# A change to a kernel

A Trainium2 kernel in raw Bass. Each change is traced through the code before it is run; then its result is given, and at the end why.

## The inputs

The reference program's inputs, by name, type and shape:

~~~text
x: float32 [8, 256, 128]
ctx_1024: float32 [8, 256, 128]
g_xattn: float32 [2]
g_ffn: float32 [2]
L0_xattn_igate_w: float32 [8, 384]
L0_xattn_igate_b: float32 [8]
L0_xattn_fgate_w: float32 [8, 384]
L0_xattn_fgate_b: float32 [8]
L0_xattn_ln_scale: float32 [128]
L0_ffn_gate_w: float32 [128, 8]
L0_ffn_w1: float32 [8, 128, 512]
L0_ffn_w3: float32 [8, 128, 512]
L0_ffn_w2: float32 [8, 512, 128]
L1_xattn_Wq: float32 [128, 128]
L1_xattn_bq: float32 [128]
L1_xattn_Wk: float32 [128, 128]
L1_xattn_bk: float32 [128]
L1_xattn_Wv: float32 [128, 128]
L1_xattn_bv: float32 [128]
L1_xattn_We: float32 [8, 128, 128]
L1_xattn_be: float32 [8, 128]
L1_xattn_Wo: float32 [128, 128]
L1_xattn_bo: float32 [128]
L1_ffn_router_weight: float32 [16, 128]
L1_ffn_e_bias: float32 [16]
L1_ffn_gate_w: float32 [16, 64, 128]
L1_ffn_up_w: float32 [16, 64, 128]
L1_ffn_down_w: float32 [16, 128, 64]
L1_ffn_sh_gate_w: float32 [128, 128]
L1_ffn_sh_up_w: float32 [128, 128]
L1_ffn_sh_down_w: float32 [128, 128]
~~~

## The kernel

This version passes the check below. Parts that the changes do not touch are left out, as marked.

~~~python
from contextlib import ExitStack
import concourse.bass as bass
from concourse import mybir
P = 128
B, S, D = 8, 256, 128
T = B * S
NT = T // P
CH = S // P
H0, DH0 = 8, 16
VW = DH0 + 1
BH = B * H0
E0, F0 = 8, 512
FC0 = F0 // P
NBLK = (2 * T + E0 * (P - 1)) // P
NBLK += NBLK % 2
H1, DH1 = 16, 8
HG, HJ = 4, 4
ST = P // HJ
NU = 2 * CH * HG
SM = 3 * DH1
EO = 8
E1, I1, K1 = 16, 64, 4
# ... lines 23 to 25 left out
TT = 512
LN_EPS = 1e-5
NORM_EPS = 1e-6
NEG = -1.0e30
LOWEST = -3.0e38
ALU = mybir.AluOpType
ACT = mybir.ActivationFunctionType
AX = mybir.AxisListType
# ... lines 34 to 37 left out
U32 = mybir.dt.uint32
def layout(widths):
    at, out = 0, {}
    for name, w in widths:
        out[name] = (at, at + w)
        at += w
    return out, at
CONST, NCONST = layout([
    ("ident", P), ("future", P), ("before", P), ("of_seq", B), ("neg_of_head", H0),
    ("of_head", H0), ("quarter_of_head", H0), ("quarter_block", H0 * VW), ("block_start", NT),
    ("not_first", P), ("block_index", NBLK * E0), ("rev8", E0), ("rev16", E1),
    ("query_lo", 1), ("key_lo", 1), ("expert_cols", (FC1 - 1) * P),
])
PARAM, NPARAM = layout([
    ("gwq", 2 * H0), ("gwk", 2 * H0), ("gwv", 2 * H0), ("gate_b", 2), ("ln_scale", D), ("gates", 4),
    ("router0", E0), ("router1", E1), ("e_bias", E1), ("bq", HG), ("bk", HG), ("bv", D),
    ("wv", D), ("wo", D), ("be", EO), ("bo", D),
])
def rd(ap):
    return ap.bitcast(F32R)
class Chain:
    def __init__(self, eng, sem):
        self.eng, self.sem, self.base, self.n, self.turn, self.per = eng, sem, 0, 0, None, 0
    def enter(self, turn, per):
        self.base, self.n, self.turn, self.per = self.base + self.n, 0, turn, per
    def leave(self, turns):
        assert self.n == self.per, (self.n, self.per)
        self.base, self.n, self.turn = self.base + turns * self.per, 0, None
    def value(self):
        return self.base + self.n if self.turn is None else self.turn * self.per + (self.base + self.n)
    def link(self, ins):
        ins.then_inc(self.sem, 1)
        self.n += 1
        self.eng.wait_ge(self.sem, self.value())
def ge(eng, sem, value):
    if not (isinstance(value, int) and value <= 0):
        eng.wait_ge(sem, value)
def pipelined(eng, n, stages, extra=None, peel=0):
    least, most = min(lag for _, lag in stages), max(lag for _, lag in stages)
    first = most + peel
    def turn(k, parity):
        for stage, lag in stages:
            if not isinstance(k, int) or 0 <= k - lag < n + (stage is extra):
                stage(k - lag, (parity - lag) % 2)
    passes = (n + least - first) // 2
    for k in range(least, first):
        turn(k, k % 2)
    with eng.Fori(0, passes) as it:
        for i in range(2):
            turn(it * 2 + (first + i), (first + i) % 2)
    for k in range(first + 2 * passes, n + most):
        turn(k, k % 2)
def turns(eng, n, ahead, behind, peel, turn):
    first = behind + peel
    passes = (n - ahead - first) // 2
    for k in range(-ahead, first):
        turn(k, k % 2)
    with eng.Fori(0, passes) as it:
        for i in range(2):
            turn(it * 2 + (first + i), (first + i) % 2)
    for k in range(first + 2 * passes, n + behind):
        turn(k, k % 2)
def among(b, n):
    return not isinstance(b, int) or 0 <= b < n
def loads(b, i, units):
    return units * (b // 2 + 1) if isinstance(b, int) else (b - i) * (units // 2) + units
def build(nc, a, scr_x, scr_y, out, stage=9):
    es = ExitStack()
    with es:
        def sb(name, shape, dt=F32, stack=es):
            return stack.enter_context(nc.sbuf_tensor(name, shape, dt))
        def sem(name):
            return es.enter_context(nc.semaphore(name))
        ps = [es.enter_context(nc.psum_tensor(f"bank{i}", [P, 512], F32)) for i in range(4)]
        pw = [es.enter_context(nc.psum_tensor(f"wide{i}", [P, 1024], F32)) for i in range(2)]
# ... lines 113 to 115 left out
        xn = sb("xn", [P, NT, D])
# ... lines 117 to 124 left out
        def C(name):
            return con[:, CONST[name][0]:CONST[name][1]]
        def A(name):
            return par[:, PARAM[name][0]:PARAM[name][1]]
        ffn = ExitStack()
        wh = sb("w13h", [P, 2 * E0 * F0], F32, ffn)
        wl = sb("w13l", [P, 2 * E0 * F0], F32, ffn)
        ml = ExitStack()
        wst = [sb(f"wst{i}", [P, F0], F32, ml) for i in range(2)]
        zero = sb("zero", [P, P], F32, ml)
        vaug = sb("vaug", [P, NT, H0 * VW], F32, ml)
        num = sb("num", [P, NT, H0 * VW], F32, ml)
        gwc = sb("gwc", [P, 2 * H0], F32, ml)
        lnsg = sb("lnsg", [P, D], F32, ml)
        ident_bf = sb("ident_bf", [P, P], BF16, ml)
        future_bf = sb("future_bf", [P, 4, P], BF16, ml)
# ... lines 141 to 148 left out
        LS = [sb(f"LS{i}", [P, 3 * P], F32, ml) for i in range(2)]
# ... lines 150 to 158 left out
        mo = ExitStack()
        w2 = sb("w2", [P, E0 * F0], F32, mo)
        rt = sb("rt", [P, 8, NT * E0], F32, mo)
        sm = sb("sm", [P, 8, NT], F32, mo)
        ex = sb("ex", [P, 4, E0], F32, mo)
        cmpb = sb("cmpb", [P, NBLK * E0], F32, mo)
        routed = sb("routed", [P, NT * E0], BF16, mo)
        slot = sb("slot", [P, 2, NT], U32, mo)
        share = sb("share", [P, 2, NT], F32, mo)
        bcol = sb("bcol", [1, 2, NBLK], F32, mo)
        boff = sb("boff", [1, NBLK], I32, mo)
        xg = [sb(f"xg{i}", [P, D], F32, mo) for i in range(2)]
        xgh = [sb(f"xgh{i}", [P, P], F32, mo) for i in range(2)]
        xgl = [sb(f"xgl{i}", [P, P], F32, mo) for i in range(2)]
        sg = [sb(f"sg{i}", [P, F0], F32, mo) for i in range(2)]
        hb = [sb(f"hb{i}", [P, F0], F32, mo) for i in range(2)]
        hT = [sb(f"hT{i}", [P, F0], F32, mo) for i in range(2)]
        yb = [sb(f"yb{i}", [P, D], F32, mo) for i in range(2)]
        gy = [sb(f"gy{i}", [P, NT, D], F32, mo) for i in range(2)]
        mo.close()
        ffn.close()
        at3 = ExitStack()
        Kd = [sb(f"Kd{i}", [P, HG, HJ, S], F32, at3) for i in range(2)]
        Qd = sb("Qd", [P, HG, HJ, S], F32, at3)
        vp = [sb(f"vp{i}", [P, CH, H1, ST], F32, at3) for i in range(2)]
# ... lines 184 to 205 left out
        on = sb("on", [P, CH, D], F32, at3)
# ... lines 207 to 230 left out
        s_v = sem("dve_step")
# ... lines 232 to 235 left out
        s_xn = sem("xn_ready")
# ... lines 237 to 270 left out
        s_clr = sem("scratch_cleared")
# ... lines 272 to 280 left out
        s_sc = sem("tokens_scattered")
        s_xg = [sem(f"block_tokens_{i}_loaded") for i in range(2)]
# ... lines 283 to 287 left out
        s_hb = sem("hidden_ready")
        s_H = sem("hidden_transposed_in_psum")
        s_hT = sem("hidden_transposed_copied")
        s_Y = sem("block_out_in_psum")
        s_yb = sem("block_out_copied")
        s_ys = [sem(f"block_out_{i}_stored") for i in range(2)]
        s_gy = [sem(f"tile_{t}_gathered") for t in range(NT)]
        s_x2 = sem("x2_ready")
        c_w = sem("attention_weights_loaded")
        c_wa = sem("mean_expert_ready")
        c_wp = sem("output_weights_in_psum")
        c_wc = sem("output_weights_ready")
        c_z = sem("attention_zeros_ready")
# ... lines 301 to 350 left out
        def _(sp):
            sp.dma_start(x[:], a["x_nat"].rearrange("p (t d) -> p t d", d=D)).then_inc(s_x, 16)
            sp.dma_start(con[:], a["const"]).then_inc(s_con, 16)
            sp.dma_start(par[:], a["param"]).then_inc(s_par, 16)
            sp.dma_start(ctxT[:], a["ctxT"]).then_inc(s_ctx, 16)
            sp.dma_start(vaug[:], a["vaug"].rearrange("p (t d) -> p t d", d=H0 * VW)).then_inc(s_va, 16)
            sp.wait_ge(s_zero, 1)
            sp.dma_start(scr_x.rearrange("(r p) d -> p r d", p=P),
                         zero[:].unsqueeze(1).broadcast_to([P, NBLK, D])).then_inc(s_clr, 16)
            for b in range(B):
                sp.wait_ge(s_gT, b // 2 + 1)
                for k in range(2):
                    sp.dma_start(g64[b * H0:(b + 1) * H0, k, :],
                                 xn_gates(xn)[k * H0:(k + 1) * H0, b * S:(b + 1) * S]).then_inc(s_g64, 16)
            with sp.Fori(0, B // 2) as it:
                for i in range(2):
                    sp.wait_ge(s_free, it * 2 + (i + 1))
                    sp.dma_start(ctS[i][:], a["ctxT"][:, bass.ds((it * 2 + i) * S, S)]).then_inc(s_ct[i], 16)
                    for u in (2 * i, 2 * i + 1):
                        sp.wait_ge(s_wl, it * 4 + (u + 1))
                        sp.dma_start(wst[u % 2][:], a["w13"][:, bass.ds((it * 4 + u) * F0, F0)])\
                            .then_inc(s_w[u % 2], 16)
            if stage == 1:
                sp.wait_ge(s_x1, 1)
                sp.dma_start(out.rearrange("p (t d) -> p t d", d=D), x[:]).then_inc(s_out, 16)
                sp.wait_ge(s_out, 16)
                sp.wait_ge(s_clr, 16)
                return
            sp.wait_ge(s_x1, 1)
            sp.wait_ge(s_wl, 2 + 2 * E0)
            sp.wait_ge(s_clr, 16)
            sp.dma_start(w2[:], a["w2"]).then_inc(s_w2, 16)
            sp.wait_ge(s_sc, 16 * 2 * NT)
            def load_block(j, i):
                ge(sp, s_T, j - 1)
                sp.dma_start(xg[i][:], scr_x[bass.ds(j * P, P), :]).then_inc(s_xg[i], 16)
            pipelined(sp, NBLK, [(load_block, 0)], peel=2)
            if stage == 2:
                sp.wait_ge(s_x2, NT)
                sp.dma_start(out.rearrange("p (t d) -> p t d", d=D), x[:]).then_inc(s_out, 16)
                sp.wait_ge(s_out, 16)
                return
            sp.wait_ge(s_yb, NBLK)
            for dst, name in ((wqs, "wqs"), (wks, "wks")):
                sp.dma_start(dst[:], a[name]).then_inc(c_w, 16)
            sp.dma_start(we[:], a["we"].rearrange("p (e d) -> p e d", d=D)).then_inc(c_w, 16)
            sp.wait_ge(c_z, 5)
            def place(k, i):
                if among(k + 1, B):
                    ge(sp, c_V, k)
                    sp.dma_start(ctS[1 - i][:], a["ctxT"][:, bass.ds((k + 1) * S, S)]).then_inc(c_ct[1 - i], 16)
                    sp.wait_ge(c_ks, k + 2)
                    for j in range(HJ):
                        rows = slice(j * ST, (j + 1) * ST)
                        sp.dma_start(Kd[1 - i][rows, :, j, :], Kn[rows, :, :]).then_inc(c_kd[1 - i], 16)
                ge(sp, c_P2, k * NU)
                if among(k + 1, B):
                    sp.dma_start(Kst[1 - i][:], Kn[:]).then_inc(c_kst[1 - i], 16)
                if among(k, B):
                    sp.wait_ge(c_q2, k * 2 + 2)
                    for j in range(HJ):
                        rows = slice(j * ST, (j + 1) * ST)
                        sp.dma_start(Qd[rows, :, j, :], Q2[rows, :, :]).then_inc(c_qd, 16)
            turns(sp, B, 1, 0, 2, place)
            sp.wait_ge(s_x3, B)
# ... lines 416 to 427 left out
        def ln_stats(dve, v, src, k, eps=LN_EPS):
            for t in range(NT):
                dve.bn_stats(st[:, t, :], src[:, t, :]).then_inc(v.sem, 1)
            v.n += NT
            dve.wait_ge(v.sem, v.value())
            v.link(dve.tensor_tensor(lnw[:, 0, :], st[:, :, 1], st[:, :, 4], ALU.add))
            v.link(dve.tensor_scalar(lnw[:, 0, :], lnw[:, 0, :], 0.5, None, ALU.mult))
            v.link(dve.tensor_tensor(lnw[:, 1, :], st[:, :, 1], st[:, :, 4], ALU.subtract))
            v.link(dve.tensor_tensor(lnw[:, 1, :], lnw[:, 1, :], lnw[:, 1, :], ALU.mult))
            v.link(dve.tensor_tensor(lnw[:, 2, :], st[:, :, 2], st[:, :, 5], ALU.add))
            v.link(dve.tensor_scalar(lnw[:, 2, :], lnw[:, 2, :], 1.0 / D, eps, ALU.mult, ALU.add))
            dve.scalar_tensor_tensor(out=lnw[:, 3, :], in0=lnw[:, 1, :], scalar=0.25, in1=lnw[:, 2, :],
                                     op0=ALU.mult, op1=ALU.add).then_inc(s_var, 1)
            dve.wait_ge(s_var, k)
            dve.wait_ge(s_pow, k)
            v.link(dve.tensor_tensor(lnw[:, 5, :], lnw[:, 4, :], lnw[:, 4, :], ALU.mult))
            v.link(dve.tensor_tensor(lnw[:, 5, :], lnw[:, 5, :], lnw[:, 3, :], ALU.mult))
            v.link(dve.tensor_scalar(lnw[:, 5, :], lnw[:, 5, :], -0.5, 1.5, ALU.mult, ALU.add))
            v.link(dve.tensor_tensor(lnw[:, 6, :], lnw[:, 5, :], lnw[:, 4, :], ALU.mult))
        def ln_apply(dve, dst, src, sem):
            for t in range(NT):
                dve.tensor_scalar(dst[:, t, :], src[:, t, :], lnw[:, 0, t:t + 1], lnw[:, 6, t:t + 1],
                                  ALU.subtract, ALU.mult).then_inc(sem, 1)
        def ln_power(act, ch, k):
            act.wait_ge(s_var, k)
            ch.link(act.activation(lnw[:, 4, :], lnw[:, 3, :], ACT.Ln))
            act.activation(lnw[:, 4, :], lnw[:, 4, :], ACT.Exp, scale=-0.5).then_inc(s_pow, 1)
        def pick(dve, v, val, eq, sel, top, first, rev, m, n):
            wide = lambda t: t.unsqueeze(2).broadcast_to([P, m, n])
            v.link(dve.tensor_reduce(top, val, AX.X, ALU.max))
            v.link(dve.tensor_tensor(eq, val, wide(top), ALU.is_equal))
            v.link(dve.tensor_tensor(eq, eq, rev.unsqueeze(1).broadcast_to([P, m, n]), ALU.mult))
            v.link(dve.tensor_reduce(first, eq, AX.X, ALU.max))
            v.link(dve.tensor_tensor(sel, eq, wide(first), ALU.is_equal))
            v.link(dve.scalar_tensor_tensor(out=val, in0=sel, scalar=NEG, in1=val, op0=ALU.mult, op1=ALU.add))
        @block.vector
        def _(dve):
            v = Chain(dve, s_v)
            dve.memset(zero[:], 0.0).then_inc(s_zero, 1)
            dve.wait_ge(s_x, 16)
            ln_stats(dve, v, x, 1)
# ... lines 469 to 471 left out
            dve.tensor_copy(ident_bf[:], C("ident")).then_inc(s_bc, 1)
            dve.tensor_copy(future_bf[:], C("future").unsqueeze(1).broadcast_to([P, 4, P])).then_inc(s_bc, 1)
            dve.tensor_copy(rd(dlt[:]), C("of_head").unsqueeze(2).broadcast_to([P, H0, P])).then_inc(s_bc, 1)
            dve.tensor_copy(before_bf[:], C("before")).then_inc(s_bc, 1)
            dve.memset(ones_bf[:], 1.0).then_inc(s_bc, 1)
            dve.memset(ahl[:, 2 * P:], 1.0).then_inc(s_bc, 1)
            dve.tensor_tensor(gwc[:], A("gwk"), A("gwv"), ALU.add).then_inc(s_bc, 1)
            dve.wait_ge(s_tg, 1)
            dve.tensor_scalar(lnsg[:], A("ln_scale"), tg[:, 0:1], None, ALU.mult).then_inc(s_bc, 1)
            dve.wait_ge(s_bc, 8)
            for i in range(4):
                dve.wait_ge(s_tr, i + 1)
                dve.tensor_copy(xT[:, bass.ts(i, 512)], ps[i][:]).then_inc(s_xT, 1)
            IG, FG, AZ, EZ, L, LF, CS, AA, MM, ONE = range(10)
            g = lambda i: g64[:, i, :]
            dve.memset(g(ONE), 1.0).then_inc(s_v, 1)
            v.n += 1
            dve.wait_ge(s_g64, 16 * 2 * B)
# ... lines 490 to 505 left out
            dve.tensor_tensor(rd(Rm[:]), mhl[:].unsqueeze(1).broadcast_to([P, H0, S]),
                              C("neg_of_head").unsqueeze(2).broadcast_to([P, H0, S]), ALU.mult).then_inc(s_bc, 1)
            dve.wait_ge(s_wps, 4)
            dve.tensor_copy(wT[:], ps[0][:, 0:4 * BH].rearrange("p (c r) -> p c r", r=BH)).then_inc(s_wT, 1)
# ... lines 510 to 512 left out
            def prepare(it, i):
                b = it * 2 + i
                dve.wait_ge(s_free, it * 2 + (i + 1))
                dve.tensor_scalar(rd(LS[i][:]), ahl[:], con[:, bass.ds(CONST["of_seq"][0] + b, 1)], None,
                                  ALU.mult).then_inc(s_ls, 1)
                dve.tensor_tensor(Ks[i][:].rearrange("p (h d) -> p h d", d=DH0),
                                  vh(vaug[:, b * CH, :])[:, :, 0:DH0],
                                  wT[:, 0, bass.ds(b * H0, H0)].unsqueeze(2).broadcast_to([P, H0, DH0]),
                                  ALU.mult).then_inc(s_ks, 1)
            with dve.Fori(0, B // 2) as it:
                for i in range(2):
                    prepare(it, i)
                for u in range(4):
# ... lines 526 to 531 left out
                    if c == 0:
                        dve.wait_ge(s_st, it * 2 + (i + 1))
                        dve.tensor_tensor(stm[:], ps[1][:, 0:H0 * VW], C("quarter_block"), ALU.mult).then_inc(s_stm, 1)
                        dve.wait_ge(s_PV, it * 4 + (u + 3))
                        dve.tensor_copy(num[:, b * CH, :], ps[0][:, 0:H0 * VW]).then_inc(s_num, 1)
                    else:
                        dve.wait_ge(s_I, it * 2 + (i + 1))
# ... lines 539 to 542 left out
                        dve.wait_ge(s_PV, it * 4 + (u + 3))
                        dve.tensor_tensor(num[:, b * CH + 1, :], tmp[:], ps[0][:, 0:H0 * VW], ALU.add).then_inc(s_num, 1)
            dve.wait_ge(s_num, NT)
            n4 = num[:].rearrange("p t (h w) -> p (t h) w", w=VW)
# ... lines 547 to 556 left out
            v.n += NT
            dve.wait_ge(s_v, v.value())
            v.link(dve.tensor_tensor(xn[:], xn[:], lnsg[:].unsqueeze(1).broadcast_to([P, NT, D]), ALU.mult))
            dve.tensor_tensor(x[:], x[:], xn[:], ALU.add).then_inc(s_x1, 1)
            dve.wait_ge(s_x1, 1)
            if stage == 1:
                return
            dve.wait_ge(s_wl, 2 + 2 * E0)
            dve.wait_ge(s_clr, 16)
            ln_stats(dve, v, x, 3)
            ln_apply(dve, xn, x, s_xn)
            te = lambda t: t.rearrange("p (t e) -> p t e", e=E0)
            tile1 = lambda t: t.unsqueeze(2).broadcast_to([P, NT, E0])
            pr, eq, s1, s2, tc, inc, pos, one = (rt[:, i, :] for i in range(8))
            dve.memset(one, 1.0).then_inc(s_v, 1)
            v.n += 1
            dve.wait_ge(s_lg, 1)
            lg = pw[0][:, 0:NT * E0]
            v.link(dve.tensor_reduce(sm[:, 0, :], te(lg), AX.X, ALU.max))
            dve.tensor_tensor(te(pr), te(lg), tile1(sm[:, 0, :]), ALU.subtract).then_inc(s_lx, 1)
            dve.wait_ge(s_ex, 1)
            v.link(dve.tensor_reduce(sm[:, 0, :], te(eq), AX.X, ALU.add))
# ... lines 579 to 581 left out
            pick(dve, v, te(pr), te(eq), te(s2), sm[:, 3, :], sm[:, 4, :], C("rev8"), NT, E0)
            dve.tensor_tensor(routed[:], s1, s2, ALU.add).then_inc(s_ro, 1)
            v.link(dve.tensor_tensor(sm[:, 4, :], sm[:, 2, :], sm[:, 3, :], ALU.add))
            v.link(dve.reciprocal(sm[:, 5, :], sm[:, 4, :]))
            v.link(dve.tensor_scalar(sm[:, 5, :], sm[:, 5, :], tg[:, 1:2], None, ALU.mult))
            for k in range(2):
                v.link(dve.tensor_tensor(share[:, k, :], sm[:, 2 + k, :], sm[:, 5, :], ALU.mult))
            et = lambda t: t.rearrange("p (e t) -> p e t", t=NT)
            dve.wait_ge(s_rk, 1)
            v.link(dve.tensor_copy(et(tc), ps[0][:, P:2 * P].rearrange("p (t e) -> p e t", e=E0)))
            v.link(dve.tensor_tensor_scan(inc, C("not_first"), tc, 0.0, ALU.mult, ALU.add))
            v.link(dve.tensor_tensor(et(pos), et(inc)[:, :, NT - 1].unsqueeze(2).broadcast_to([P, E0, NT]),
                                     C("block_start").unsqueeze(1).broadcast_to([P, E0, NT]), ALU.is_gt))
# ... lines 595 to 601 left out
            for k, s in enumerate((s1, s2)):
                v.link(dve.tensor_tensor(eq, s, pos, ALU.mult))
                v.link(dve.tensor_reduce(sm[:, 6 + k, :], te(eq), AX.X, ALU.add))
                dve.tensor_copy(slot[:, k, :], sm[:, 6 + k, :]).then_inc(s_sl, 1)
            b3 = lambda t: t.rearrange("p (j e) -> p j e", e=E0)
            v.link(dve.tensor_tensor(b3(cmpb[0:1, :]), b3(C("block_index")[0:1, :]),
# ... lines 608 to 611 left out
            def split_tokens(j, i):
                dve.wait_ge(s_T, j + 1)
                ge(dve, s_U, j - 1)
                dve.tensor_copy(rd(xgh[i][:]), ps[0][:, 0:P]).then_inc(s_xp, 1)
                dve.wait_ge(s_xp, j * 2 + 1)
                dve.tensor_tensor(rd(xgl[i][:]), ps[0][:, 0:P], xgh[i][:], ALU.subtract).then_inc(s_xp, 1)
            def hidden(j, i):
                dve.wait_ge(s_U, j + 1)
                dve.wait_ge(s_sg, j + 1)
                ge(dve, s_H, j - 1)
                dve.tensor_tensor(hb[i][:], sg[i][:], pw[1][:, i * F0:(i + 1) * F0], ALU.mult).then_inc(s_hb, 1)
            def block_out(j, i):
                dve.wait_ge(s_Y, j + 1)
                if isinstance(j, int):
                    ge(dve, s_ys[i], 16 * (j // 2))
                else:
                    dve.wait_ge(s_ys[i], (j - i) * 8)
                dve.tensor_copy(yb[i][:], ps[3][:, 0:P]).then_inc(s_yb, 1)
            pipelined(dve, NBLK, [(split_tokens, -1), (hidden, 0), (block_out, 2)], peel=2)
            def prepare_attention():
                for i in range(2):
                    dve.memset(Kd[i][:], 0.0).then_inc(c_z, 1)
                    dve.memset(vp[i][:], 0.0).then_inc(c_z, 1)
                dve.memset(Qd[:], 0.0).then_inc(c_z, 1)
                dve.memset(mp[:], 0.0).then_inc(c_z, 1)
                dve.wait_ge(c_z, 6)
                for i in range(2):
                    dve.memset(vp[i][:, :, :, DH1:DH1 + 1], 1.0).then_inc(c_z, 1)
                dve.wait_ge(c_z, 8)
                v.link(dve.tensor_scalar(bqs[:], A("bq"), float(DH1) ** -0.5, None, ALU.mult))
                dve.wait_ge(c_w, 48)
                v.link(dve.tensor_reduce(wem[:], we[:].rearrange("p e d -> p d e"), AX.X, ALU.add))
                v.link(dve.tensor_scalar(wem[:], wem[:], tg[:, 2:3], 1.0 / EO, ALU.mult, ALU.mult))
                v.link(dve.tensor_reduce(bem[:], A("be"), AX.X, ALU.add))
                v.link(dve.tensor_scalar(bem[:], bem[:], tg[:, 2:3], 1.0 / EO, ALU.mult, ALU.mult))
                dve.tensor_copy(bemb[:], bem[:, 0:1].broadcast_to([P, P])).then_inc(c_wa, 1)
                dve.wait_ge(c_wp, 1)
                dve.tensor_copy(wc[:], ps[0][:, 0:P]).then_inc(c_wc, 1)
                dve.scalar_tensor_tensor(out=cb[:], in0=A("bo"), scalar=tg[:, 2:3], in1=ps[0][:, P:2 * P],
                                         op0=ALU.mult, op1=ALU.add).then_inc(c_wc, 1)
                dve.wait_ge(c_wc, 2)
            if stage > 2:
                prepare_attention()
            for t in range(NT):
                dve.wait_ge(s_gy[t], 32)
                dve.scalar_tensor_tensor(out=xn[:, t, :], in0=gy[0][:, t, :], scalar=share[:, 0, t:t + 1],
                                         in1=x[:, t, :], op0=ALU.mult, op1=ALU.add).then_inc(s_v, 1)
                v.n += 1
                dve.wait_ge(s_v, v.value())
                dve.scalar_tensor_tensor(out=x[:, t, :], in0=gy[1][:, t, :], scalar=share[:, 1, t:t + 1],
                                         in1=xn[:, t, :], op0=ALU.mult, op1=ALU.add).then_inc(s_x2, 1)
            dve.wait_ge(s_x2, NT)
            if stage == 2:
                return
            ln_stats(dve, v, x, 4)
            ln_apply(dve, xn, x, s_xn)
            dve.wait_ge(s_xn, 3 * NT)
            v.link(dve.tensor_tensor(x[:], x[:], cb[:].unsqueeze(1).broadcast_to([P, NT, D]), ALU.add))
            def take_max(b, n):
                c, g, half = n // 8, n // 2 % 4, n % 2
                dve.wait_ge(c_P1, b * NU + (n + 1))
                h = g * HJ + half * 2
                dve.tensor_reduce(mx[:, c, h:h + 2], pw[0][:, half * 512:(half + 1) * 512]
                                  .rearrange("p (j t) -> p j t", t=S), AX.X, ALU.max).then_inc(c_R, 1)
            def split_max(b):
                dve.wait_ge(c_R, b * NU + NU)
                ge(dve, c_MT, b)
                col = lambda k: mp[:].rearrange("p c g (j r) -> p c (g j) r", r=ST)[:, :, :, SM + k]
                dve.tensor_scalar(rd(col(0)), mx[:], -1.0, None, ALU.mult).then_inc(c_mp, 1)
                dve.wait_ge(c_mp, b * 2 + 1)
                dve.scalar_tensor_tensor(out=rd(col(1)), in0=mx[:], scalar=-1.0, in1=col(0),
                                         op0=ALU.mult, op1=ALU.subtract).then_inc(c_mp, 1)
            def add_values(b, i):
                dve.wait_ge(c_V, b + 1)
                ge(dve, c_PV, (b - 1) * HG)
                dve.tensor_tensor(vp[i][:, :, :, 0:DH1],
                                  ps[0][:, 0:CH * D].rearrange("p (c h d) -> p c h d", h=H1, d=DH1),
                                  A("bv").rearrange("p (h d) -> p h d", d=DH1).unsqueeze(1).broadcast_to([P, CH, H1, DH1]),
                                  ALU.add).then_inc(c_vp, 1)
            def add_max(b, i):
                dve.wait_ge(c_MT, b + 1)
                dve.wait_ge(c_qs, b + 1)
                ge(dve, c_qd, b * 64)
                for k in range(2):
                    dve.tensor_tensor(rd(Q2[:, 2 * k:2 * k + 2, :]), Qs[i][:, 2 * k:2 * k + 2, :],
                                      ps[k][:].rearrange("p (g s) -> p g s", s=S), ALU.add).then_inc(c_q2, 1)
            def normalize(b, i):
                dve.wait_ge(c_OT, b + 1)
                for c in range(CH):
                    o = ps[2 + c][:].rearrange("p (h r) -> p h r", r=ST)
                    dve.reciprocal(rec[:, c, :], o[:, :, DH1]).then_inc(c_rec, 1)
                dve.wait_ge(c_rec, b * 2 + 2)
                ge(dve, c_nT, b)
                for c in range(CH):
                    o = ps[2 + c][:].rearrange("p (h r) -> p h r", r=ST)
                    dve.tensor_tensor(on[:, c, :].rearrange("p (h d) -> p h d", d=DH1), o[:, :, 0:DH1],
                                      rec[:, c, :].unsqueeze(2).broadcast_to([P, H1, DH1]), ALU.mult).then_inc(c_on, 1)
            def residual3(b, i):
                dve.wait_ge(c_Y, b + 1)
                dve.tensor_tensor(x[:, bass.ds(b * CH, CH), :], x[:, bass.ds(b * CH, CH), :],
                                  ps[3][:, 0:CH * D].rearrange("p (c d) -> p c d", d=D), ALU.add).then_inc(s_x3, 1)
# ... lines 713 to 733 left out
            for i in range(4):
                at = slice(i * 512, (i + 1) * 512)
                dve.wait_ge(s_xT, 13 + i)
                v.link(dve.tensor_copy(rd(xTh[:, at]), xT[:, at]))
                dve.tensor_tensor(rd(xTl[:, at]), xT[:, at], xTh[:, at], ALU.subtract).then_inc(d_xT, 1)
            SC, SB, MK, EQ, SEL, ACC = (r1[:, i, :] for i in range(6))
            te = lambda t: t.rearrange("p (t e) -> p t e", e=E1)
# ... lines 741 to 745 left out
            W = [r4[:, i, :] for i in range(12)]
# ... lines 747 to 800 left out
        def _(act):
# ... lines 802 to 805 left out
            for i in range(4):
                act.wait_ge(s_gps, i + 1)
                bank = (pw[0][:, 0:512], pw[0][:, 512:1024], pw[1][:, 0:512], pw[1][:, 512:1024])[i]
                act.activation(xn_gates(xn)[:, i * 512:(i + 1) * 512], bank[0:2 * H0, :], ACT.Copy).then_inc(s_gT, 1)
            IG, FG, AZ, EZ, L, LF, CS, AA, MM, ONE = range(10)
            g = lambda i: g64[:, i, :]
# ... lines 812 to 835 left out
            ln_power(act, ch, 3)
            for i in range(4):
                act.wait_ge(s_tr, 5 + i)
                act.activation(xT[:, i * 512:(i + 1) * 512], ps[i][:], ACT.Copy).then_inc(s_xT, 1)
            act.wait_ge(s_lx, 1)
            act.activation(rt[:, 1, :], rt[:, 0, :], ACT.Exp).then_inc(s_ex, 1)
            def silu(j, i):
                act.wait_ge(s_G, j + 1)
                ge(act, s_hb, j - 1)
                act.activation(sg[i][:], pw[0][:, i * F0:(i + 1) * F0], ACT.Silu).then_inc(s_sg, 1)
            def copy_hidden(j, i):
                act.wait_ge(s_H, j + 1)
                ge(act, s_Y, j - 1)
                act.activation(hT[i][:], ps[1 + i][:], ACT.Copy).then_inc(s_hT, 1)
            pipelined(act, NBLK, [(silu, 0), (copy_hidden, 1)], peel=2)
            if stage == 2:
                return
            ln_power(act, ch, 4)
            for i in range(4):
                act.wait_ge(s_tr, 9 + i)
                act.activation(xT[:, i * 512:(i + 1) * 512], ps[i][:], ACT.Copy).then_inc(s_xT, 1)
            def exponentials(b, n):
                g, c, half = n // 4, n // 2 % 2, n % 2
                act.wait_ge(c_P2, b * NU + (n + 1))
                if n % 4 == 0:
                    ge(act, c_PV, b * HG + (g - 1))
                act.activation(et3[g % 2][c][:, 2 * half:2 * half + 2, :],
                               pw[1][:, half * 512:(half + 1) * 512].rearrange("p (j s) -> p j s", s=S), ACT.Exp)\
                    .then_inc(c_X, 1)
            def copy_sums(b, k):
                act.wait_ge(c_PV, b * HG + (2 * k + 2))
                if k == 0:
                    ge(act, c_OT, b)
                act.activation(o32[:, 2 * k:2 * k + 2, :], ps[2 + k][:].rearrange("p (g s) -> p g s", s=S), ACT.Copy)\
                    .then_inc(c_O, 1)
            def copy_keys(b):
                act.wait_ge(c_K, b + 1)
                ge(act, c_ks, b)
                for g in range(HG):
                    act.activation(k32[:, g, :], ps[g // 2][:, g % 2 * S:(g % 2 + 1) * S], ACT.Identity,
                                   bias=A("bk")[:, g:g + 1]).then_inc(c_k32, 1)
                act.wait_ge(c_k32, b * HG + HG)
                act.activation(rd(khi[:]), k32[:], ACT.Copy, scale=C("key_lo")).then_inc(c_khi, 1)
            def copy_queries(b):
                act.wait_ge(c_Q, b + 1)
                ge(act, c_qs, b)
                for g in range(HG):
                    act.activation(q32[:, g, :], ps[g // 2][:, g % 2 * S:(g % 2 + 1) * S], ACT.Identity,
                                   bias=bqs[:, g:g + 1], scale=float(DH1) ** -0.5).then_inc(c_q32, 1)
                act.wait_ge(c_q32, b * HG + HG)
                act.activation(rd(qhi[:]), q32[:], ACT.Copy, scale=C("query_lo")).then_inc(c_qhi, 1)
            def copy_turned(b):
                act.wait_ge(c_nT, b + 1)
                ge(act, c_Y, b)
                act.activation(onT[:], ps[2][:, 0:CH * P].rearrange("p (c s) -> p c s", s=P), ACT.Copy)\
                    .then_inc(c_nc, 1)
# ... lines 892 to 911 left out
            for i in range(4):
                act.wait_ge(s_tr, 13 + i)
                act.activation(xT[:, i * 512:(i + 1) * 512], ps[i][:], ACT.Copy).then_inc(s_xT, 1)
            act.wait_ge(d_w, 32)
            for k in range(2):
                at = slice(k * FC1 * P, (k + 1) * FC1 * P)
                act.activation(rd(guh[:, at]), graw[:, at], ACT.Copy).then_inc(d_wh, 1)
            act.wait_ge(d_lg, 1)
            act.activation(r1[:, 0, :], pw[0][:, 0:NT * E1], ACT.Exp, scale=-1.0).then_inc(d_sg, 1)
# ... lines 921 to 926 left out
        def _(pool):
# ... lines 928 to 932 left out
            with pool.Fori(0, B // 2) as it:
                for i in range(2):
# ... lines 935 to 939 left out
                    for u in (2 * i, 2 * i + 1):
                        pool.wait_ge(s_wh, it * 4 + (u + 1))
                        at = bass.ds((it * 4 + u) * F0, F0)
                        pool.tensor_tensor(rd(wl[:, at]), wst[u % 2][:], wh[:, at], ALU.subtract).then_inc(s_wl, 1)
            if stage == 1:
                return
            pool.wait_ge(s_clr, 16)
            pool.wait_ge(s_xn, 2 * NT)
            for k in range(2):
                pool.wait_ge(s_sl, k + 1)
                for t in range(NT):
                    pool.indirect_dma_start(out=scr_x, out_offset=bass.IndirectOffsetOnAxis(slot[:, k, t:t + 1], axis=0),
                                            in_=xn[:, t, :], in_offset=None).then_inc(s_sc, 16)
            def store_block(j, i):
                pool.wait_ge(s_yb, j + 1)
                pool.dma_start(scr_y[bass.ds(j * P, P), :], yb[i][:]).then_inc(s_ys[i], 16)
            pipelined(pool, NBLK, [(store_block, 0)])
            for i in range(2):
                pool.wait_ge(s_ys[i], 16 * (NBLK // 2))
            for t in range(NT):
                for k in range(2):
                    pool.indirect_dma_start(out=gy[k][:, t, :], out_offset=None, in_=scr_y,
                                            in_offset=bass.IndirectOffsetOnAxis(slot[:, k, t:t + 1], axis=0))\
                        .then_inc(s_gy[t], 16)
            if stage == 2:
                return
            def split(k, i):
                if not among(k + 1, B):
                    return
                pool.wait_ge(c_khi, k + 2)
                if among(k, B):
                    pool.wait_ge(c_kd[i], loads(k, i, 64))
                    pool.wait_ge(c_kst[i], loads(k, i, 16))
                pool.tensor_tensor(rd(Kn[:]), k32[:], khi[:], ALU.subtract).then_inc(c_ks, 1)
                pool.wait_ge(c_qhi, k + 2)
                ge(pool, c_q2, k * 2)
                pool.tensor_tensor(rd(Qs[1 - i][:]), q32[:], qhi[:], ALU.subtract).then_inc(c_qs, 1)
# ... lines 977 to 982 left out
            for k in range(2):
                at = slice(k * FC1 * P, (k + 1) * FC1 * P)
                pool.wait_ge(d_wh, k + 1)
                pool.tensor_tensor(rd(gul[:, at]), graw[:, at], guh[:, at], ALU.subtract).then_inc(d_wl, 1)
        @block.tensor
        def _(pe):
            def turn_xn(use):
                for i in range(4):
                    pe.wait_ge(s_xn, use * NT + 4 * (i + 1))
                    for k in range(4):
                        ins = pe.transpose(ps[i][:, k * P:(k + 1) * P], xn[:, 4 * i + k, :], C("ident"))
                    ins.then_inc(s_tr, 1)
# ... lines 995 to 1075 left out
            def tokens(j, i):
                ge(pe, s_xp, j * 2)
                if isinstance(j, int):
                    pe.wait_ge(s_xg[i], 16 * (j // 2 + 1))
                else:
                    pe.wait_ge(s_xg[i], (j - i) * 8 + 16)
                pe.transpose(ps[0][:, 0:P], xg[i][:], C("ident")).then_inc(s_T, 1)
            def up(j, i):
                at = pe.value_load(boff[0:1, bass.ds(j, 1)], min_val=0, max_val=(E0 - 1) * F0)
                pe.wait_ge(s_xp, j * 2 + 2)
                for bank, m, free, ready in ((pw[0], 0, s_sg, s_G), (pw[1], 1, s_hb, s_U)):
                    o = bank[:, i * F0:(i + 1) * F0]
                    ge(pe, free, j - 1)
                    hi, lo = (w[:, bass.ds(at + m * E0 * F0, F0)] for w in (wh, wl))
                    pe.matmul(o, rd(xgh[i][:]), rd(hi), start=True, stop=False)
                    pe.matmul(o, rd(xgh[i][:]), rd(lo), start=False, stop=False)
                    pe.matmul(o, rd(xgl[i][:]), rd(hi), start=False, stop=True).then_inc(ready, 1)
            def turn_hidden(j, i):
                pe.wait_ge(s_hb, j + 1)
                ge(pe, s_hT, j - 1)
                for c in range(FC0):
                    ins = pe.transpose(ps[1 + i][:, c * P:(c + 1) * P], hb[i][:, c * P:(c + 1) * P], C("ident"))
                ins.then_inc(s_H, 1)
            def down(j, i):
                at = pe.value_load(boff[0:1, bass.ds(j, 1)], min_val=0, max_val=(E0 - 1) * F0)
                pe.wait_ge(s_hT, j + 1)
                ge(pe, s_yb, j)
                for c in range(FC0):
                    ins = pe.matmul(ps[3][:, 0:P], hT[i][:, c * P:(c + 1) * P], w2[:, bass.ds(at + c * D, D)],
                                    start=(c == 0), stop=(c == FC0 - 1))
                ins.then_inc(s_Y, 1)
# ... lines 1107 to 1116 left out
            def scores_for_max(b, i, n):
                c, g, half = n // 8, n // 2 % 4, n % 2
                if n == 0:
                    pe.wait_ge(c_qs, b + 1)
                    pe.wait_ge(c_kd[i], loads(b, i, 64))
                ge(pe, c_R, b * NU + (n - 1) if n else (b - 1) * NU + (NU - 1))
                pe.matmul(pw[0][:, half * 512:(half + 1) * 512], rd(Qs[i][:, g, c * P:(c + 1) * P]),
                          rd(Kd[i][:, g, 2 * half:2 * half + 2, :]), start=True, stop=True).then_inc(c_P1, 1)
            def scores_less_max(b, i, n):
                g, c, half = n // 4, n // 2 % 2, n % 2
                if n == 0:
                    pe.wait_ge(c_qd, b * 64 + 64)
                    pe.wait_ge(c_kst[i], loads(b, i, 16))
                ge(pe, c_X, b * NU + (n - 1) if n else (b - 1) * NU + (NU - 1))
                pe.matmul(pw[1][:, half * 512:(half + 1) * 512], rd(Kst[i][:, g, c * P:(c + 1) * P]),
                          rd(Qd[:, g, 2 * half:2 * half + 2, :]), start=True, stop=True).then_inc(c_P2, 1)
# ... lines 1133 to 1145 left out
            def keys(b):
                ge(pe, c_q2, (b - 1) * 2)
                for g in range(HG):
                    ins = pe.matmul(ps[g // 2][:, g % 2 * S:(g % 2 + 1) * S], wks[:, g * P:(g + 1) * P],
                                    ctxT[:, bass.ds(b * S, S)], start=True, stop=True)
                ins.then_inc(c_K, 1)
            def queries(b):
                pe.wait_ge(c_k32, b * HG + HG)
                for g in range(HG):
                    ins = pe.matmul(ps[g // 2][:, g % 2 * S:(g % 2 + 1) * S], wqs[:, g * P:(g + 1) * P],
                                    xT[:, bass.ds(b * S, S)], start=True, stop=True)
                ins.then_inc(c_Q, 1)
            def values(b, i):
                pe.wait_ge(c_ct[i], loads(b, i, 16))
                pe.wait_ge(c_q32, min(b + 2, B) * HG if isinstance(b, int) else b * HG + 2 * HG)
                for c in range(CH):
                    ins = pe.matmul(ps[0][:, c * D:(c + 1) * D], ctS[i][:, c * P:(c + 1) * P], A("wv"),
                                    start=True, stop=True)
                ins.then_inc(c_V, 1)
            def max_rows(b):
                pe.wait_ge(c_mp, b * 2 + 2)
                pe.wait_ge(c_vp, b + 1)
                for g in range(HG):
                    for c in range(CH):
                        at = g % 2 * S + c * P
                        ins = pe.transpose(ps[g // 2][:, at:at + P], mp[:, c, g, :], C("ident"))
                ins.then_inc(c_MT, 1)
            def turn_sums(b):
                pe.wait_ge(c_O, b * 2 + 2)
                for c in range(CH):
                    for g in range(HG):
                        ins = pe.transpose(ps[2 + c][:, g * P:(g + 1) * P], o32[:, g, c * P:(c + 1) * P], C("ident"))
                ins.then_inc(c_OT, 1)
            def turn_attention(b):
                pe.wait_ge(c_on, b * 2 + 2)
                for c in range(CH):
                    ins = pe.transpose(ps[2][:, c * P:(c + 1) * P], on[:, c, :], C("ident"))
                ins.then_inc(c_nT, 1)
            def attention_out(b):
                pe.wait_ge(c_nc, b + 1)
                for c in range(CH):
                    ins = pe.matmul(ps[3][:, c * D:(c + 1) * D], onT[:, c, :], wc[:], start=True, stop=True)
                ins.then_inc(c_Y, 1)
# ... lines 1189 to 1249 left out
            def down2(it, k):
                pe.wait_ge(d_h1, it * (2 * FC1) + (k * FC1 + FC1 + 2))
                pe.wait_ge(d_h, it * (2 * (FC1 - 1)) + ((k + 1) * (FC1 - 1) + 2))
                for q in range(TT // P):
                    for c in range(FC1):
                        ins = pe.matmul(ps[2 + k][:, q * D:(q + 1) * D], hT1[k][:, c, q * P:(q + 1) * P], dn[:, c, :],
                                        start=(c == 0), stop=(c == FC1 - 1))
                ins.then_inc(d_Y, 1)
            with pe.Fori(0, T // TT // 2) as it:
# ... lines 1259 to 1264 left out
                down2(it, 1)
def xn_gates(xn):
    return xn[0:2 * H0, :, :].rearrange("p t d -> p (t d)")
def kernel(**inputs):
# ... lines 1269 to 1271 left out
    nc = bacc.Bacc("TRN2", target_bir_lowering=False, num_devices=1)
    arrays = lay_out(np, {k: np.asarray(v) for k, v in inputs.items()})
    aps = {}
    for name, arr in arrays.items():
        aps[name] = nc.dram_tensor("in_" + name, arr.shape, mybir.dt.from_np(arr.dtype), kind="ExternalInput").ap()
    out = nc.dram_tensor("out", (P, NT * D), F32, kind="ExternalOutput").ap()
    scr_x = nc.dram_tensor("scratch_x", (NBLK * P, D), F32).ap()
    scr_y = nc.dram_tensor("scratch_y", (NBLK * P, D), F32).ap()
    build(nc, aps, scr_x, scr_y, out)
    r = run(nc, [{"in_" + n: t for n, t in arrays.items()}], core_ids=[0])
    got = r.results[0]["out"]
    return np.ascontiguousarray(got.reshape(P, NT, D).transpose(1, 0, 2).reshape(B, S, D))
def lay_out(np, v):
    f = np.float32
    def tiles(t):
        return t.reshape(NT, P, D).transpose(1, 0, 2)
# ... lines 1288 to 1296 left out
    c["of_seq"][:] = (r[:, None] % BH) // H0 == np.arange(B)
    c["of_head"][:] = r[:, None] % H0 == np.arange(H0)
    c["neg_of_head"][:] = -1.0 * (r[:, None] % H0 == np.arange(H0))
    c["quarter_of_head"][:] = 0.25 * (r[:, None] // DH0 == np.arange(H0))
    c["quarter_block"][:] = np.repeat(0.25 * (r[:, None] // DH0 == np.arange(H0)), VW, 1)
    c["block_start"][:] = P * np.arange(NT)
    c["not_first"][:] = np.arange(P) % NT != 0
    c["block_index"][:] = np.repeat(np.arange(NBLK), E0)
    c["rev8"][:] = E0 - np.arange(E0)
    c["rev16"][:] = E1 - np.arange(E1)
    c["query_lo"][:, 0] = 1.0 * (r % ST // DH1 == 2)
    c["key_lo"][:, 0] = 1.0 * (r % ST // DH1 == 1)
    for e in range(E1):
        for row in (e, E1 + e):
# ... lines 1311 to 1317 left out
    q["gate_b"][:BH, 0] = np.tile(v["L0_xattn_igate_b"], B)
    q["gate_b"][:BH, 1] = np.tile(v["L0_xattn_fgate_b"], B)
# ... lines 1320 to 1326 left out
    for w, wt, bias in ((wqs, "L1_xattn_Wq", "bq"), (wks, "L1_xattn_Wk", "bk")):
# ... lines 1328 to 1359 left out
~~~

## The check

Each version is built for the chip and then run in the instruction-level simulator with its race detector on. The run must end, and the outputs must be finite and agree with the reference within bounds. A version can fail by a data race, a semaphore race, a deadlock, NaN or inf, wrong values, a read of memory that it has not written, or a refusal by the build. The simulator fills memory that was never written with NaN and refuses most reads of bytes that still belong to an earlier tile.

## Change 1, to the kernel above

~~~diff
--- before.py
+++ after.py
@@ -44,7 +44,7 @@
     return out, at
 CONST, NCONST = layout([
     ("ident", P), ("future", P), ("before", P), ("of_seq", B), ("neg_of_head", H0),
-    ("of_head", H0), ("quarter_of_head", H0), ("quarter_block", H0 * VW), ("block_start", NT),
+    ("of_head", H0), ("quarter_of_head", H0), ("quarter_block", H0 * VW), ("block_start", NT), ("result_row", NT), ("spare_row", NBLK),
     ("not_first", P), ("block_index", NBLK * E0), ("rev8", E0), ("rev16", E1),
     ("query_lo", 1), ("key_lo", 1), ("expert_cols", (FC1 - 1) * P),
 ])
@@ -131,7 +131,7 @@
         wl = sb("w13l", [P, 2 * E0 * F0], F32, ffn)
         ml = ExitStack()
         wst = [sb(f"wst{i}", [P, F0], F32, ml) for i in range(2)]
-        zero = sb("zero", [P, P], F32, ml)
+        zero = sb("zero", [P, D + 2], F32, ml)
         vaug = sb("vaug", [P, NT, H0 * VW], F32, ml)
         num = sb("num", [P, NT, H0 * VW], F32, ml)
         gwc = sb("gwc", [P, 2 * H0], F32, ml)
@@ -164,7 +164,6 @@
         cmpb = sb("cmpb", [P, NBLK * E0], F32, mo)
         routed = sb("routed", [P, NT * E0], BF16, mo)
         slot = sb("slot", [P, 2, NT], U32, mo)
-        share = sb("share", [P, 2, NT], F32, mo)
         bcol = sb("bcol", [1, 2, NBLK], F32, mo)
         boff = sb("boff", [1, NBLK], I32, mo)
         xg = [sb(f"xg{i}", [P, D], F32, mo) for i in range(2)]
@@ -174,7 +173,11 @@
         hb = [sb(f"hb{i}", [P, F0], F32, mo) for i in range(2)]
         hT = [sb(f"hT{i}", [P, F0], F32, mo) for i in range(2)]
         yb = [sb(f"yb{i}", [P, D], F32, mo) for i in range(2)]
-        gy = [sb(f"gy{i}", [P, NT, D], F32, mo) for i in range(2)]
+        xa = [sb(f"xa{i}", [P, NT, D + 2], F32, mo) for i in range(2)]
+        dw = sb("dw", [P, NBLK, 2], F32, mo)
+        rows = sb("rows", [P, NBLK], U32, mo)
+        row = [sb(f"row{i}", [P, 1], U32, mo) for i in range(2)]
+        wt = [sb(f"wt{i}", [P, 1], F32, mo) for i in range(2)]
         mo.close()
         ffn.close()
         at3 = ExitStack()
@@ -291,7 +294,10 @@
         s_Y = sem("block_out_in_psum")
         s_yb = sem("block_out_copied")
         s_ys = [sem(f"block_out_{i}_stored") for i in range(2)]
-        s_gy = [sem(f"tile_{t}_gathered") for t in range(NT)]
+        s_xa = sem("tokens_copied")
+        s_dw = sem("slot_rows_and_weights_loaded")
+        s_rw = sem("block_rows_and_weights_ready")
+        s_y2 = [sem(f"results_{t}_loaded") for t in range(4)]
         s_x2 = sem("x2_ready")
         c_w = sem("attention_weights_loaded")
         c_wa = sem("mean_expert_ready")
@@ -356,7 +362,7 @@
             sp.dma_start(vaug[:], a["vaug"].rearrange("p (t d) -> p t d", d=H0 * VW)).then_inc(s_va, 16)
             sp.wait_ge(s_zero, 1)
             sp.dma_start(scr_x.rearrange("(r p) d -> p r d", p=P),
-                         zero[:].unsqueeze(1).broadcast_to([P, NBLK, D])).then_inc(s_clr, 16)
+                         zero[:].unsqueeze(1).broadcast_to([P, NBLK, D + 2])).then_inc(s_clr, 16)
             for b in range(B):
                 sp.wait_ge(s_gT, b // 2 + 1)
                 for k in range(2):
@@ -381,12 +387,20 @@
             sp.wait_ge(s_clr, 16)
             sp.dma_start(w2[:], a["w2"]).then_inc(s_w2, 16)
             sp.wait_ge(s_sc, 16 * 2 * NT)
+            sp.dma_start(dw[:], scr_x[:, D:D + 2].rearrange("(j p) w -> p j w", p=P)).then_inc(s_dw, 16)
             def load_block(j, i):
                 ge(sp, s_T, j - 1)
-                sp.dma_start(xg[i][:], scr_x[bass.ds(j * P, P), :]).then_inc(s_xg[i], 16)
+                sp.dma_start(xg[i][:], scr_x[bass.ds(j * P, P), 0:D]).then_inc(s_xg[i], 16)
             pipelined(sp, NBLK, [(load_block, 0)], peel=2)
+            for i in range(2):
+                sp.wait_ge(s_ys[i], 16 * (NBLK // 2))
+            for q in range(4):
+                for k in range(2):
+                    at = slice(1 + k * T + q * 4 * P, 1 + k * T + (q + 1) * 4 * P)
+                    sp.dma_start(xa[k][:, 4 * q:4 * q + 4, 0:D], scr_y[at, :].rearrange("(t p) d -> p t d", p=P))\
+                        .then_inc(s_y2[q], 16)
             if stage == 2:
-                sp.wait_ge(s_x2, NT)
+                sp.wait_ge(s_x2, 4)
                 sp.dma_start(out.rearrange("p (t d) -> p t d", d=D), x[:]).then_inc(s_out, 16)
                 sp.wait_ge(s_out, 16)
                 return
@@ -585,7 +599,8 @@
             v.link(dve.reciprocal(sm[:, 5, :], sm[:, 4, :]))
             v.link(dve.tensor_scalar(sm[:, 5, :], sm[:, 5, :], tg[:, 1:2], None, ALU.mult))
             for k in range(2):
-                v.link(dve.tensor_tensor(share[:, k, :], sm[:, 2 + k, :], sm[:, 5, :], ALU.mult))
+                v.link(dve.tensor_tensor(xa[k][:, :, D + 1], sm[:, 2 + k, :], sm[:, 5, :], ALU.mult))
+                v.link(dve.tensor_scalar(xa[k][:, :, D], C("result_row"), float(k * T), None, ALU.add))
             et = lambda t: t.rearrange("p (e t) -> p e t", t=NT)
             dve.wait_ge(s_rk, 1)
             v.link(dve.tensor_copy(et(tc), ps[0][:, P:2 * P].rearrange("p (t e) -> p e t", e=E0)))
@@ -626,7 +641,14 @@
                     ge(dve, s_ys[i], 16 * (j // 2))
                 else:
                     dve.wait_ge(s_ys[i], (j - i) * 8)
-                dve.tensor_copy(yb[i][:], ps[3][:, 0:P]).then_inc(s_yb, 1)
+                dve.tensor_copy(row[i][:], rows[:, bass.ds(j, 1)])
+                dve.tensor_copy(wt[i][:], dw[:, bass.ds(j, 1), 1]).then_inc(s_rw, 1)
+                dve.wait_ge(s_rw, j + 1)
+                dve.tensor_scalar(yb[i][:], ps[3][:, 0:P], wt[i][:], None, ALU.mult).then_inc(s_yb, 1)
+            dve.wait_ge(s_dw, 16)
+            v.link(dve.tensor_scalar(cmpb[:, 0:NBLK], dw[:, :, 0], 0.0, None, ALU.is_equal))
+            v.link(dve.tensor_tensor(cmpb[:, 0:NBLK], cmpb[:, 0:NBLK], C("spare_row"), ALU.mult))
+            v.link(dve.tensor_tensor(rows[:], dw[:, :, 0], cmpb[:, 0:NBLK], ALU.add))
             pipelined(dve, NBLK, [(split_tokens, -1), (hidden, 0), (block_out, 2)], peel=2)
             def prepare_attention():
                 for i in range(2):
@@ -652,15 +674,12 @@
                 dve.wait_ge(c_wc, 2)
             if stage > 2:
                 prepare_attention()
-            for t in range(NT):
-                dve.wait_ge(s_gy[t], 32)
-                dve.scalar_tensor_tensor(out=xn[:, t, :], in0=gy[0][:, t, :], scalar=share[:, 0, t:t + 1],
-                                         in1=x[:, t, :], op0=ALU.mult, op1=ALU.add).then_inc(s_v, 1)
-                v.n += 1
-                dve.wait_ge(s_v, v.value())
-                dve.scalar_tensor_tensor(out=x[:, t, :], in0=gy[1][:, t, :], scalar=share[:, 1, t:t + 1],
-                                         in1=xn[:, t, :], op0=ALU.mult, op1=ALU.add).then_inc(s_x2, 1)
-            dve.wait_ge(s_x2, NT)
+            for q in range(4):
+                t4 = slice(4 * q, 4 * q + 4)
+                dve.wait_ge(s_y2[q], 32)
+                v.link(dve.tensor_tensor(x[:, t4, :], x[:, t4, :], xa[0][:, t4, 0:D], ALU.add))
+                dve.tensor_tensor(x[:, t4, :], x[:, t4, :], xa[1][:, t4, 0:D], ALU.add).then_inc(s_x2, 1)
+            dve.wait_ge(s_x2, 4)
             if stage == 2:
                 return
             ln_stats(dve, v, x, 4)
@@ -839,6 +858,9 @@
                 act.activation(xT[:, i * 512:(i + 1) * 512], ps[i][:], ACT.Copy).then_inc(s_xT, 1)
             act.wait_ge(s_lx, 1)
             act.activation(rt[:, 1, :], rt[:, 0, :], ACT.Exp).then_inc(s_ex, 1)
+            act.wait_ge(s_xn, 2 * NT)
+            for k in range(2):
+                act.activation(xa[k][:, :, 0:D], xn[:], ACT.Copy).then_inc(s_xa, 1)
             def silu(j, i):
                 act.wait_ge(s_G, j + 1)
                 ge(act, s_hb, j - 1)
@@ -944,23 +966,18 @@
             if stage == 1:
                 return
             pool.wait_ge(s_clr, 16)
-            pool.wait_ge(s_xn, 2 * NT)
             for k in range(2):
                 pool.wait_ge(s_sl, k + 1)
+                pool.wait_ge(s_xa, k + 1)
                 for t in range(NT):
                     pool.indirect_dma_start(out=scr_x, out_offset=bass.IndirectOffsetOnAxis(slot[:, k, t:t + 1], axis=0),
-                                            in_=xn[:, t, :], in_offset=None).then_inc(s_sc, 16)
+                                            in_=xa[k][:, t, :], in_offset=None).then_inc(s_sc, 16)
             def store_block(j, i):
                 pool.wait_ge(s_yb, j + 1)
-                pool.dma_start(scr_y[bass.ds(j * P, P), :], yb[i][:]).then_inc(s_ys[i], 16)
+                pool.wait_ge(s_dw, 16)
+                pool.indirect_dma_start(out=scr_y, out_offset=bass.IndirectOffsetOnAxis(row[i][:], axis=0),
+                                        in_=yb[i][:], in_offset=None).then_inc(s_ys[i], 16)
             pipelined(pool, NBLK, [(store_block, 0)])
-            for i in range(2):
-                pool.wait_ge(s_ys[i], 16 * (NBLK // 2))
-            for t in range(NT):
-                for k in range(2):
-                    pool.indirect_dma_start(out=gy[k][:, t, :], out_offset=None, in_=scr_y,
-                                            in_offset=bass.IndirectOffsetOnAxis(slot[:, k, t:t + 1], axis=0))\
-                        .then_inc(s_gy[t], 16)
             if stage == 2:
                 return
             def split(k, i):
@@ -1275,8 +1292,8 @@
     for name, arr in arrays.items():
         aps[name] = nc.dram_tensor("in_" + name, arr.shape, mybir.dt.from_np(arr.dtype), kind="ExternalInput").ap()
     out = nc.dram_tensor("out", (P, NT * D), F32, kind="ExternalOutput").ap()
-    scr_x = nc.dram_tensor("scratch_x", (NBLK * P, D), F32).ap()
-    scr_y = nc.dram_tensor("scratch_y", (NBLK * P, D), F32).ap()
+    scr_x = nc.dram_tensor("scratch_x", (NBLK * P, D + 2), F32).ap()
+    scr_y = nc.dram_tensor("scratch_y", (1 + 2 * T + NBLK * P, D), F32).ap()
     build(nc, aps, scr_x, scr_y, out)
     r = run(nc, [{"in_" + n: t for n, t in arrays.items()}], core_ids=[0])
     got = r.results[0]["out"]
@@ -1300,6 +1317,8 @@
     c["quarter_of_head"][:] = 0.25 * (r[:, None] // DH0 == np.arange(H0))
     c["quarter_block"][:] = np.repeat(0.25 * (r[:, None] // DH0 == np.arange(H0)), VW, 1)
     c["block_start"][:] = P * np.arange(NT)
+    c["result_row"][:] = 1 + P * np.arange(NT) + r[:, None]
+    c["spare_row"][:] = 1 + 2 * T + P * np.arange(NBLK) + r[:, None]
     c["not_first"][:] = np.arange(P) % NT != 0
     c["block_index"][:] = np.repeat(np.arange(NBLK), E0)
     c["rev8"][:] = E0 - np.arange(E0)
~~~

### Trace

1. The diff in order.
- CONST gains `result_row` (16) and `spare_row` (40). `zero` becomes [P, 130].
- `share` and `gy` go. `xa`, `dw`, `rows`, `row` and `wt` come, in `mo`.
- `s_gy` goes. `s_xa`, `s_dw`, `s_rw` and `s_y2[4]` come.
- SP: the clear is 130 wide. It loads `dw`, loads `xg` from columns 0:D, waits `s_ys`, and loads `xa[k]` from `scr_y`. The stage 2 wait on `s_x2` becomes 4.
- DVE: weights go to column D+1 and rows to column D of `xa`. `rows` is computed, `block_out` scales by `wt`, and the final sum runs in four groups.
- ACT copies `xn` into `xa`. Pool scatters `xa`, then scatters `yb` by `row`; the gathers go.
- DRAM `scr_x` and `scr_y` change shape. Two constants are filled.

2. Sizes. NBLK = (4096 + 1016)//128 = 39, made even: 40. `con` grows by 224 B per partition. In `mo`, `xa` is 2·16·130·4 = 16640 B against 16384 for `gy`, `dw` adds 320, `rows` 160, `row` and `wt` 16, and `share` frees 128. The growth is small, and the total cannot be formed because many allocations are left out.

3. Clear and scatter of `scr_x`. The memset covers all of `zero[:]`, so all 130 columns of every row are zeroed. SP waits `s_zero` before the DMA, and Pool waits `s_clr` 16 before scattering. Source rows `xa[k][:, t, :]` are 130 wide and `scr_x` is (5120, 130), so the shapes agree.

4. Are all 130 columns of `xa` written before Pool reads them? Columns 0:D come from ACT after `act.wait_ge(s_xn, 2 * NT)`, and `pool.wait_ge(s_xa, k + 1)` follows. Column D+1 and column D are `v.link` instructions on DVE, each waited. They precede the slot copy that raises `s_sl`, on which Pool waits k+1. The ACT and DVE columns are disjoint bytes, so no order between them is needed.

5. Does early writing of `xa` hit live `ml` bytes that share its addresses? ACT starts only at `s_xn` 32, raised by DVE after `s_x1`, `dve.wait_ge(s_wl, 2 + 2 * E0)` and `dve.wait_ge(s_clr, 16)`. The printed readers of `wst`, `zero`, `vaug` and `num` have then finished. The later `xn` overwrite in `ln_apply` is ordered after ACT's read through `s_xa`, Pool, `s_sc`, the blocks and `s_y2`.

6. Index arithmetic. `result_row` is 1 + 128t + p, plus k·2048 from the `tensor_scalar`: k=0 gives 1..2048 and k=1 gives 2049..4096. An empty slot holds 0 in column D. `is_equal` gives 1 there, and `rows` becomes 4097 + 128j + p, at most 4097 + 4992 + 127 = 9216. `scr_y` has 1 + 4096 + 5120 = 9217 rows, so the last is in bounds. All values lie below 2^24, hence exact in fp32, and the output is U32. Destinations within one DMA are unique, since each real (token, k) has one slot and spare rows differ; the Trainium skill's DMA page asks for such uniqueness.

7. `dw`. SP waits `s_sc` 16·2·16 = 512, so every scatter has landed, then loads [P, 40, 2]. Slot j·128+p lands at partition p, block j, the same placement as `xg` of block j. DVE waits `s_dw` 16 before the three linked operations. `cmpb` is first used for the block search on DVE; the lines that finish that use are partly left out, and PE reads `boff`, not `cmpb`, in the printed code.

8. `block_out`, j=0, i=0: the `s_ys` wait is zero. `row[0]` is copied without an increment, `wt[0]` is copied with `s_rw` → 1, DVE waits 1, and the scale raises `s_yb` → 1. At j=2: `s_ys[0]` ≥ 16, so store 0 has read `row[0]` and `yb[0]`. In the loop at j=20, i=0: 160 = 16·10. The last, j=39, i=1, is peeled and waits 16·19 = 304, exactly the earlier stores of its parity. `wt[i]` of j−2 was read by the scale whose `s_yb` released that store, so overwriting it is ordered too.

9. Does the missing increment on `row[i]` leave Pool reading stale indices? Pool waits `s_yb` j+1, raised by the third DVE instruction, which itself starts only after the wait on the second one. The GPSIMD and PSUM pages call the VectorE queue strict FIFO, and the vector page says the stale window after a DVE write is removed by one intervening DVE op or a semaphore. Here both stand between the `row` copy and `s_yb`: the `wt` copy and its waited `s_rw`. The read is of a finished write on that rule, though it is the thinnest ordering in the diff.

10. Operands of the scale: one tensor input in PSUM `ps[3]`, pointer scalar `wt[i][:]` [P,1] in SBUF, fp32 output in SBUF. This is legal. PE's next `down` waits `ge(pe, s_yb, j)`, after the scale that is the only reader of `ps[3]`. Empty slots give finite 0·0, since the token row and weight are zero.

11. Result loads. SP waits 16·20 = 320 on both `s_ys`, so all scatters have landed. For k=1, q=3 the slice is 3585..4097, exclusive end, and all its rows are real and written. The target `xa[k][:, 12:16, 0:D]` was last read by scatters already waited on in `s_sc`. Each `s_y2[q]` receives 2·16, and DVE waits for the full 32, so mixed completions cannot meet it early.

12. Final sum. For each group, the first add is linked, then the second raises `s_x2`; DVE waits 4 before `ln_stats`. The weight was already applied per slot in `yb`, so x + w0·y0 + w1·y1 is kept up to rounding. The printed `s_x2` waits are all changed to 4.

13. Is there a cycle? DVE waits `s_dw` before its pipeline; SP needs `s_sc`; Pool needs `s_sl` and `s_xa`. All `s_sl` increments precede DVE's wait, and ACT's copies precede its `silu` stages. SP's `s_ys` wait needs DVE, PE, ACT and Pool only, and its block loads are all issued by then. `prepare_attention` waits `c_w` 48, which SP reaches after the result loads, with nothing from DVE owed to them. The chain is acyclic.

14. Can attention tensors overwrite `xa` before the sums? `Kd`, `Qd` and `vp` total 32768 + 16384 + 8192 = 57344 B, inside the 65536 B of `wh` and `wl`. The remaining early targets, such as `wqs`, `mp` and `cb`, have allocations left out. In the old code `gy` also stayed live past `prepare_attention`. Counted within `mo`, the start of `xa` moves down 128 B and its end up 128 B, with `dw` to `wt` beyond. These unseen addresses stay open and carry no finding.

15. Names: `rows = slice(...)` in `place` is local to that nested function, so the outer tensor stays visible to DVE. The result-load `at` is also local to SP's function.

16. Weighing: the printed lines show no certain or possible fault. The riskiest new access is Pool's scatter through `row[i]`, closed by `pool.wait_ge(s_yb, j + 1)` behind `dve.wait_ge(s_rw, j + 1)`. Residual risk lies in that unmarked copy and in overlaid addresses not printed. The forecast is a pass.

Verdict before the run: it passes the check (chance of passing: 72 in 100).

### Result

The version passed the check.

## Why change 1 passed

A near version failed with a data race:

~~~text
RaceCondition: Single-core race (core 0)
WRITE(scratch_y) without proper synchronization with prior op WRITE(scratch_y) that updates block_out_0_stored to 288, but this WRITE only waited on block_out_0_stored >= 272. Both are SDMA packets (numbered per (queue, engine) ring, over the whole run, in the order their producers registered them): prior is packets on SWDGE queue 0 (qPoolDynamic) engines 0,1,2,3,4,5,6,7,8,9,10,11,12,13,14,15 (#66 on engine 0); current is packets on SWDGE queue 0 (qPoolDynamic) engines 0,1,2,3,4,5,6,7,8,9,10,11,12,13,14,15 (#67 on engine 0): the two DMAs spray these bytes over their engines differently (or the [cut]
[cut]
~~~

From that version to this one (the hunks that bear on the fault; 2 others are left out):

~~~diff
--- before.py
+++ after.py
@@ -45,5 +45,5 @@
 CONST, NCONST = layout([
     ("ident", P), ("future", P), ("before", P), ("of_seq", B), ("neg_of_head", H0),
-    ("of_head", H0), ("quarter_of_head", H0), ("quarter_block", H0 * VW), ("block_start", NT), ("result_row", NT),
+    ("of_head", H0), ("quarter_of_head", H0), ("quarter_block", H0 * VW), ("block_start", NT), ("result_row", NT), ("spare_row", NBLK),
     ("not_first", P), ("block_index", NBLK * E0), ("rev8", E0), ("rev16", E1),
     ("query_lo", 1), ("key_lo", 1), ("expert_cols", (FC1 - 1) * P),
@@ -640,8 +642,12 @@
                 else:
                     dve.wait_ge(s_ys[i], (j - i) * 8)
-                dve.tensor_copy(rw[i][:], dw[:, bass.ds(j, 1), :]).then_inc(s_rw, 1)
+                dve.tensor_copy(row[i][:], rows[:, bass.ds(j, 1)])
+                dve.tensor_copy(wt[i][:], dw[:, bass.ds(j, 1), 1]).then_inc(s_rw, 1)
                 dve.wait_ge(s_rw, j + 1)
-                dve.tensor_scalar(yb[i][:], ps[3][:, 0:P], rw[i][:, 1:2], None, ALU.mult).then_inc(s_yb, 1)
+                dve.tensor_scalar(yb[i][:], ps[3][:, 0:P], wt[i][:], None, ALU.mult).then_inc(s_yb, 1)
             dve.wait_ge(s_dw, 16)
+            v.link(dve.tensor_scalar(cmpb[:, 0:NBLK], dw[:, :, 0], 0.0, None, ALU.is_equal))
+            v.link(dve.tensor_tensor(cmpb[:, 0:NBLK], cmpb[:, 0:NBLK], C("spare_row"), ALU.mult))
+            v.link(dve.tensor_tensor(rows[:], dw[:, :, 0], cmpb[:, 0:NBLK], ALU.add))
             pipelined(dve, NBLK, [(split_tokens, -1), (hidden, 0), (block_out, 2)], peel=2)
             def prepare_attention():
@@ -970,6 +976,6 @@
                 pool.wait_ge(s_yb, j + 1)
                 pool.wait_ge(s_dw, 16)
-                pool.indirect_dma_start(out=scr_y, out_offset=bass.IndirectOffsetOnAxis(rw[i][:, 0:1].bitcast(U32), axis=0),
-                                        in_=yb[i][:], in_offset=None, bounds_check=2 * T - 1, oob_is_err=False).then_inc(s_ys[i], 16)
+                pool.indirect_dma_start(out=scr_y, out_offset=bass.IndirectOffsetOnAxis(row[i][:], axis=0),
+                                        in_=yb[i][:], in_offset=None).then_inc(s_ys[i], 16)
             pipelined(pool, NBLK, [(store_block, 0)])
             if stage == 2:
@@ -1288,5 +1294,5 @@
     out = nc.dram_tensor("out", (P, NT * D), F32, kind="ExternalOutput").ap()
     scr_x = nc.dram_tensor("scratch_x", (NBLK * P, D + 2), F32).ap()
-    scr_y = nc.dram_tensor("scratch_y", (1 + 2 * T, D), F32).ap()
+    scr_y = nc.dram_tensor("scratch_y", (1 + 2 * T + NBLK * P, D), F32).ap()
     build(nc, aps, scr_x, scr_y, out)
     r = run(nc, [{"in_" + n: t for n, t in arrays.items()}], core_ids=[0])
@@ -1313,4 +1319,5 @@
     c["block_start"][:] = P * np.arange(NT)
     c["result_row"][:] = 1 + P * np.arange(NT) + r[:, None]
+    c["spare_row"][:] = 1 + 2 * T + P * np.arange(NBLK) + r[:, None]
     c["not_first"][:] = np.arange(P) % NT != 0
     c["block_index"][:] = np.repeat(np.arange(NBLK), E0)
~~~

The weakest place is the scatter of `yb` into `scr_y`. Consecutive stores are not ordered with each other: `block_out` at j waits only for the earlier stores of its own parity.

In the near version an empty slot kept the cleared value 0 as its row, so every block with an empty slot wrote row 0. The message shows that race. Its prior write takes `block_out_0_stored` to 288 = 16·18, which is block 34. The current write, likely block 35, was covered only to 272, the value awaited at j = 34.

Here `is_equal` marks the zeros and `spare_row` gives each its own row, 4097 + 128j + p. The highest is 9216, inside the 9217 rows. Real pairs keep rows 1 to 4096, so no two stores name the same row, and their missing order does no harm.

The deciding rule is from the message: two DMAs that write the same bytes need proper synchronization between them, such as a wait on the first one's semaphore. The Trainium skill's DMA page agrees that nothing orders DMAs across engines, and it also asks for unique scatter indices within one DMA.

The near version's `bounds_check=2 * T - 1` is 4095, while real rows reach 4096. The shown part of the message reports only the race, so what that does to the last row is not shown.

On a chip. No chip run of this version is shown, and a pass in the simulator leaves that open.

The trace in hindsight. Step 6 came nearest: it computed the spare rows, but claimed uniqueness "within one DMA". The hazard shown was between DMAs, and no step said that consecutive stores are unordered. Its ranges still imply disjoint rows.

Step 9 is false in "The GPSIMD and PSUM pages call the VectorE queue strict FIFO": the PSUM and TensorE pages say so, the GPSIMD page does not. It also stretches a measured DVE-to-DVE rule to a read on Pool's queue. The pass accepts the unmarked `row[i]` copy in the simulator only.

Steps 2, 7 and 14 left sizes, `cmpb` use and overlaid addresses to unprinted lines; the run raised no error there.

To carry over. When padded slots are scattered by an index taken from memory, check which row the empty slots name, both within one DMA and across stores in flight together; give each its own row or order the stores.
